# A change to a kernel

A Trainium2 kernel in raw Bass. Each change is traced through the code before it is run; then its result is given, and at the end why.

## The inputs

From the reference program:

~~~python
kernel_name = 'mk_seq_postln_d1_jaxref_r8_65ff3b'
~~~

The reference program's inputs, by name, type and shape:

~~~text
L0_attn_hidden_states: float32 [2, 1024, 128]
L0_attn_Wq: float32 [128, 128]
L0_attn_bq: float32 [128]
L0_attn_Wk: float32 [128, 128]
L0_attn_bk: float32 [128]
L0_attn_Wv: float32 [128, 128]
L0_attn_bv: float32 [128]
L0_ffn_ln1_g: float32 [128]
L0_ffn_ln1_b: float32 [128]
L0_ffn_ln2_g: float32 [128]
L0_ffn_ln2_b: float32 [128]
L0_ffn_wq: float32 [128, 128]
L0_ffn_bq: float32 [128]
L0_ffn_wk: float32 [128, 128]
L0_ffn_bk: float32 [128]
L0_ffn_wv: float32 [128, 128]
L0_ffn_bv: float32 [128]
L0_ffn_wo: float32 [128, 128]
L0_ffn_bo: float32 [128]
L0_ffn_gate_w: float32 [128, 8]
L0_ffn_gate_b: float32 [8]
L0_ffn_w1: float32 [8, 128, 512]
L0_ffn_b1: float32 [8, 512]
L0_ffn_w2: float32 [8, 512, 128]
L0_ffn_b2: float32 [8, 128]
~~~

## The kernel

This version passes the check below. Parts that the changes do not touch are left out, as marked.

~~~python
from contextlib import ExitStack
import numpy as np
import concourse.bass as bass
from concourse import mybir
ALU = mybir.AluOpType
ACT = mybir.ActivationFunctionType
AX_X = mybir.AxisListType.X
F32 = mybir.dt.float32
I32 = mybir.dt.int32
BF16 = mybir.dt.bfloat16
P = 128
B, SEQ, HS = 2, 1024, 128
H, D = 16, 8
BLK = 64
TT = SEQ // P
G = B * TT
E, F = 8, 512
FC = F // P
PAIRS = H // 2
UNITS = B * PAIRS
# ... lines 21 to 27 left out
SCALE = float(np.float32(1.0 / np.sqrt(D)))
EPS = 1e-5
ROOT_STEPS = 3
NQ = 4
ROWS6 = 6 * D
ROWS9 = ROWS6 + 3
# ... lines 34 to 40 stand in the diff
    return BLK * {0: 0, SEQ // BLK - 1: 1, 1: SEQ // BLK - 1}.get(i, i)
def heads_of(u):
    p, odd = divmod(u % PAIRS, 2)
    return 4 * p + odd, 4 * p + 2 + odd
class Layer:
# ... lines 46 to 56 stand in the diff
    L.kinds = ["full"]
# ... lines 58 to 75 stand in the diff
    def single_v(h, e, j, col):
        o = j // 2 * P
        return [(h, j % 2, e, (col, BLK), "upp", block_col(2 * j - 1) // P, o),
                (h, j % 2, e, (col, BLK), "low", block_col(2 * j + 2) // P, o + BLK)]
    t1, t6 = block_col(2) // P, block_col(13) // P
    first = [dict(n=512, mms=[(ALL, i * P, (t * P, P), (0, 1, 0, P)) for i, t in enumerate(range(4 * s, 4 * s + 4))])
             for s in range(2)]
    odd = dict(n=512, mms=[(ALL, 0, (0, P), (P, 4, 2 * P, P))])
    even = dict(n=512, mms=[(ALL, 0, (0, P), (2 * P, 3, 2 * P, P)),
# ... lines 85 to 87 left out
                            (UPP, 448, (block_col(1), BLK), (t7 + BLK, 1, 0, BLK))])
    own = dict(n=512, mms=[(ALL, (j - 1) * P, (j * P, P), (j * P, 1, 0, P)) for j in range(1, 5)])
    rest = dict(n=512, mms=[(ALL, (j - 5) * P, (j * P, P), (j * P, 1, 0, P)) for j in (5, 6)] +
# ... lines 91 to 96 stand in the diff
        dict(last=1, mms=both(lambda h: [(h, 0, 0, (0, P), "full", 0, 0), (h, 1, 1, (0, 512), "full", 0, 0)] +
                              [(h, 0, 0, (t * P, P), "full", t, 0) for t in range(1, 4)])),
        dict(last=3, mms=both(lambda h: [(h, 0, 2, (0, P), "full", 4, 0), (h, 1, 3, (384, BLK), "low", TT - 1, 384),
# ... lines 100 to 103 left out
        dict(last=4, mms=both(lambda h: [(h, j % 2, 4, ((j - 1) * P, P), "full", j, j // 2 * P) for j in range(1, 5)])),
        dict(last=5, mms=both(lambda h: [(h, j % 2, 5, ((j - 5) * P, P), "full", j, j // 2 * P) for j in (5, 6)] +
                              [x for a, b_ in ((1, 2), (3, 4))
                               for pair in zip(single_v(h, 5, a, 2 * P + (a - 1) * BLK),
                                               single_v(h, 5, b_, 2 * P + (b_ - 1) * BLK)) for x in pair])),
        dict(last=6, mms=both(lambda h: [x for pair in zip(single_v(h, 6, 5, 0), single_v(h, 6, 6, BLK)) for x in pair]))]
    L.kinds = ["full", "low", "upp"]
    return L
def mark_ends(L):
    flat = [(g, i, m[:2]) for g, gr in enumerate(L.av_groups) for i, m in enumerate(gr["mms"])]
    first, final = {}, {}
    for g, i, key in flat:
        first.setdefault(key, (g, i))
        final[key] = (g, i)
    for g, gr in enumerate(L.av_groups):
        gr["mms"] = [m + (first[m[:2]] == (g, i), final[m[:2]] == (g, i)) for i, m in enumerate(gr["mms"])]
    return L
QKV_STEPS = [("XT", 0, 0), ("XT", 1, 2)] + \
# ... lines 122 to 128 left out
NORM_STEPS = [("RES", 0, 0)] + [("SUM", (0, i), 4 + i) for i in range(TT // 2)] + [("ROOT", 0, 8)] + \
    [("SCALE", (0, i), 13 + i) for i in range(TT // 2)] + [("SUM", (1, i), 17 + i) for i in range(TT // 2)] + \
    [("ROOT", 1, 21)] + [("SCALE", (1, i), 26 + i) for i in range(TT // 2)] + [("AFFINE", 0, 29), ("AFFINE", 1, 32)]
POST_STEPS = [("CT", 0, 0), ("CT", 1, 2), ("WO", 0, 4), ("WO", 1, 6)] + \
# ... lines 133 to 202 stand in the diff
        def pb(name, shape, dt=F32):
            return ctx.enter_context(nc.psum_tensor(name, shape, dt))
        def sem(name):
            return ctx.enter_context(nc.semaphore(name))
        X = sb("X", [P, G, HS])
        X1 = sb("X1", [P, G, HS])
        CTX = sb("CTX", [P, TT, B, H * D])
        XT = sb("XT", [P, G * P])
        HN2 = sb("HN2", [P, G, ROW])
        VST = sb("VST", [P, TT, B, H * D])
        QS = sb("QS", [P, B, NSLOT, 2, SEQ], BF16)
        QKT = sb("QKT", [P, NQ, 2, SEQ], BF16)
        TQ = [sb(f"TQ{i}", [P, 512]) for i in range(4)]
        WRAW = sb("WRAW", [P, 3, HS])
        WQKV = sb("WQKV", [P, 3 * HS])
        WF = sb("WF", [P, 3 * HS])
        BQK = sb("BQK", [P, 2, 2])
        BV = sb("BV", [P, 2, HS])
        WO = sb("WO", [P, HS])
# ... lines 222 to 224 left out
        B1R = sb("B1R", [E * FC, P])
        IDF = sb("IDF", [P, P])
# ... lines 227 to 233 stand in the diff
        OS = sb("OS", [P, 512])
        RS = sb("RS", [P, 32])
# ... lines 236 to 263 left out
        XSB = QKT[:].rearrange("p i w t -> p (i w t)").bitcast(F32)[:, 0:SLOTS * ROW].rearrange("p (s n) -> p s n", n=ROW)
# ... lines 265 to 267 left out
        HT = [work[:, o + i * F:o + (i + 1) * F] for i in range(ROUND)]
# ... lines 269 to 271 left out
        WC = [free[:, (E + i) * WEXP:(E + i + 1) * WEXP] for i in range(2)] + \
# ... lines 273 to 275 left out
        ID1 = [sb(f"ID1{i}", [P, 1], mybir.dt.uint32) for i in range(ROUND)]
        MOE = CTX[:].rearrange("p t b c -> p (t b) c")
# ... lines 278 to 299 stand in the diff
        s_res = sem("s_res"); s_newton = sem("s_newton"); s_aff = sem("s_aff")
        s_woe = sem("s_woe"); s_oh = sem("s_oh"); s_xt = sem("s_xt"); s_xte = sem("s_xte")
        s_count = sem("s_count"); s_pos = sem("s_pos"); s_zero = sem("s_zero"); s_zeroed = sem("s_zeroed")
        s_tri = sem("s_tri"); s_jc = sem("s_jc"); s_we = sem("s_we"); s_scat = sem("s_scat")
        s_xs = [sem(f"s_xs{i}") for i in range(SLOTS // 8)]
        s_wc = sem("s_wc"); s_h = sem("s_h"); s_hte = sem("s_hte"); s_ids = sem("s_ids")
        s_y = sem("s_y"); s_ye = sem("s_ye"); s_id = sem("s_id")
        s_back = [sem(f"s_back{i}") for i in range(ROUND)]; s_moe = [sem(f"s_moe{b}") for b in range(B)]
        s_fin = sem("s_fin"); s_fin1 = sem("s_fin1")
# ... lines 309 to 329 stand in the diff
            w, half = k
            return 2 * half + (1 - w)
        def part(b, w, slot, half):
            return QS[:, b, slot, w, half * 512:(half + 1) * 512]
# ... lines 334 to 336 left out
        def root_steps(eng, ops, s, count, v, y, t):
            for i in range(ROOT_STEPS):
                for j, ins in enumerate((lambda: ops.tensor_tensor(t, y, y, ALU.mult),
# ... lines 340 to 342 left out
                    ins().then_inc(s, 1)
                    eng.wait_ge(s, count + 4 * i + j + 1)
        block = ctx.enter_context(nc.Block())
        @block.sync
        def _(sp):
# ... lines 348 to 366 left out
            sp.dma_start(GB[:], gate_b.partition_broadcast(P)).then_inc(s_small, 16)
            for i, v in enumerate((ln1_g, ln1_b, ln2_g, ln2_b, fbo)):
                sp.dma_start(ROWS[:, i, :], v.partition_broadcast(P)).then_inc(s_small, 16)
            sp.dma_start(B1R[:], b1.rearrange("e (c f) -> (e c) f", f=P)).then_inc(s_small, 16)
            sp.wait_ge(s_zero, 1)
# ... lines 372 to 374 left out
            def do(kind, li, u, k):
                v = UNITS * li + u
                if kind == "LOAD":
                    b = u // PAIRS
                    if u % PAIRS == 0:
                        if (li, b) == (0, 0):
                            sp.wait_ge(s_first, 4 * 3)
                        else:
                            sp.wait_ge(s_split4, 6 * 4 * (2 * li + b))
# ... lines 384 to 390 stand in the diff
                                     ).then_inc(s_load[v % NQ], 16)
                if kind == "MT":
                    wait_out(sp, (kind, li, u, k))
                    for h in range(2):
                        row = 64 * h + ROWS6
                        sp.dma_start(QKT[row:row + 3, v % NQ, 0, :].rearrange("s (t q) -> s t q", t=TT),
                                     MT[v % 2][h * 3 * TT:(h + 1) * 3 * TT, :]).then_inc(s_mrow[v % 2], 16)
            for act_ in ACTS:
                do(*act_)
            for i in range(NQ):
                sp.wait_ge(s_load[i], 32 * (2 * UNITS // NQ))
            sp.dma_start(WA[:, :, 0:F], w1.rearrange("e h f -> h e f")).then_inc(s_we, 16)
# ... lines 403 to 405 left out
            sp.dma_start(WA[:, :, B2_AT:B1_AT], b2.rearrange("e n -> (e n)").partition_broadcast(P)
                         .rearrange("p (e n) -> p e n", n=HS)).then_inc(s_we, 16)
# ... lines 408 to 429 left out
        def _(pool):
# ... lines 431 to 459 left out
            def do(kind, li, u, k):
                v = UNITS * li + u
                if kind == "PJQ" and (li, u) == (0, 0):
                    w, half = k
# ... lines 464 to 467 left out
                if kind in ("P0", "P1", "P2", "P3", "P4"):
                    w, half = k
                    i = piece(li, u, k)
                    c = 6 * (4 * (2 * li + u - 1) + i)
                    hi, mid, lo = (Q_HI, Q_MID, Q_LO) if w == 0 else (K_HI, K_MID, K_LO)
# ... lines 473 to 513 left out
                if kind == "V":
                    L, b = LAYERS[li], u // PAIRS
                    if u % PAIRS == 0:
                        wait_out(pool, ("PJV", li, b, 1))
                    wait(pool, s_av, before(NAV, v - 1))
                    h0 = heads_of(u)[0]
                    src = VST[:, :, b, :].rearrange("p t (r d) -> p t r d", d=D)[:, :, h0:h0 + 3:2, :]
                    for i, kd in enumerate(L.kinds):
# ... lines 522 to 536 stand in the diff
                    pool.wait_ge(s_split, c + 2)
                    nc.gpsimd.tensor_copy(m[:, :, 1, :], r).then_inc(s_split, 1)
                    pool.wait_ge(s_split, c + 3)
                    nc.gpsimd.tensor_tensor(m[:, :, 2, :], r, m[:, :, 1, :], ALU.subtract).then_inc(s_split, 1)
# ... lines 541 to 563 left out
                    pool.indirect_dma_start(out=YS, out_offset=bass.IndirectOffsetOnAxis(ap=ID1[i][:], axis=0),
                                            in_=YT[i], in_offset=None).then_inc(s_back[i], 16)
# ... lines 566 to 573 stand in the diff
            scaled = [False]
            def do(kind, li, u, k):
                v = UNITS * li + u
                if kind == "EXP" and not scaled[0]:
                    act.wait_ge(s_small, 16 * 12)
                    nc.scalar.mul(WF[:, 0:HS], WF[:, 0:HS], SCALE).then_inc(s_wready, 1)
# ... lines 580 to 622 stand in the diff
            with act.Fori(0, SLOTS // ROUND) as r:
                for i in range(ROUND):
# ... lines 625 to 628 left out
                    nc.scalar.copy(WC[i].unsqueeze(1), WA[:, bass.ds(e, 1), :]).then_inc(s_wc, 1)
# ... lines 630 to 635 left out
        def _(dve):
            chain = [0]
            def link(ins):
                chain[0] += 1
                ins.then_inc(s_dve, 1)
                dve.wait_ge(s_dve, chain[0])
            def step(ins):
                chain[0] += 1
                ins.then_inc(s_dve, 1)
# ... lines 645 to 651 left out
            def do(kind, li, u, k):
                v = UNITS * li + u
                if kind == "PJQ" and (li, u) == (0, 0):
                    w, half = k
# ... lines 656 to 663 stand in the diff
                    nc.vector.tensor_tensor(part(u, w, lo[0], half), TQ[i][:], part(u, w, mid[0], half),
                                            ALU.subtract).then_inc(s_first, 1)
                    nc.vector.tensor_copy(part(u, w, mid[1], half), part(u, w, mid[0], half)).then_inc(s_first, 1)
                if kind == "PJV":
                    if li == 1:
# ... lines 669 to 676 stand in the diff
                    if li == 1 and k[0] == 0:
                        dve.wait_ge(s_res, u + 1)
# ... lines 679 to 681 left out
                    wait(dve, s_norm, TT * n if k[0] == 0 else TT * n - TT + 2 * k[1] + 2)
                    tiles = (2 * k[1], 2 * k[1] + 1)
# ... lines 684 to 706 left out
                if kind == "AFFINE" and (li, u) == (2, 1):
                    dve.wait_ge(s_norm, TT * (4 + u) + 4 * k + 4)
                    xb = HN2[:, TT + 4 * k:TT + 4 * k + 4, 0:HS]
                    link(nc.vector.tensor_tensor(xb, xb, ROWS[:, 2:3, :].broadcast_to([P, 4, HS]), ALU.mult))
# ... lines 711 to 752 stand in the diff
                                            cells[:, :, 0:D].rearrange("p (t r) d -> p t r d", r=4),
                                            RS[:].rearrange("p (t r) -> p t r", r=4).unsqueeze(3).broadcast_to([P, TT, 4, D]),
                                            ALU.mult).then_inc(s_dread, 1)
            for act_ in ACTS:
                do(*act_)
            wait_out(dve, ("GATE", 2, 1, 0))
# ... lines 759 to 830 left out
            for b in range(B):
                g0, g1 = b * TT, (b + 1) * TT
# ... lines 833 to 845 left out
                nc.vector.tensor_scalar(NMR[:, g0:g1], NMR[:, g0:g1], -1.0, None, ALU.mult).then_inc(s_stat, 1)
# ... lines 847 to 850 left out
        @block.tensor
        def _(pe):
# ... lines 853 to 865 stand in the diff
                if n == 1:
                    return line[:, c0:c0 + width]
                cells = line.rearrange("r (c q) -> r c q", q=width)
                i, by = c0 // width, apart // width
                return cells[:, i:i + by * (n - 1) + 1:by, :]
            def spread(ps, of):
                return ps if of[1] == 1 else ps.rearrange("p (c q) -> p c q", c=of[1])
            def do(kind, li, u, k):
                v = UNITS * li + u
                if kind == "XT":
                    if li == 0:
                        pe.wait_ge(s_x[u], 16 * 5)
                    else:
                        pe.wait_ge(s_src, 2 * u + k + 1)
# ... lines 880 to 886 stand in the diff
                    if (li, u) == (1, 0):
                        pe.wait_ge(s_wready, 3)
                        pe.wait_ge(s_small, 16 * 12)
# ... lines 890 to 957 stand in the diff
                    if k == 0:
# ... lines 959 to 965 stand in the diff
                                        PR[:, (before(NX, v) + e) % RING, h, c0:c0 + cn],
                                        start=first and v % 2 == 0, stop=final and v % 2 == 1,
                                        skip_group_check=True, tile_position=(0, r))
                    ins.then_inc(s_av, 1)
                if kind == "MT":
# ... lines 971 to 987 stand in the diff
            pe.wait_ge(s_tri, 3)
            oh = OH[:].rearrange("p g e -> p (g e)")
            pe.matmul(PO[:, 0:G * E], TRI[:], oh, start=True, stop=True).then_inc(s_count, 1)
            pe.matmul(RB[0][:, 0:G * E], ONES[:], oh, start=True, stop=True).then_inc(s_count, 1)
            pe.matmul(RB[0][:, 2 * P:2 * P + 1], TRI[:], ONES[:, 0:1], start=True, stop=True).then_inc(s_count, 1)
            for q in range(SLOTS // 4):
                pe.wait_ge(s_xs[q // 2], 16)
                wait(pe, s_xte, q - 1)
                for t in range(4):
                    ins = pe.transpose(XB[q % 2][:, t * P:(t + 1) * P], XSB[:, 4 * q + t, 0:HS], IDF[:])
                ins.then_inc(s_xt, 1)
# ... lines 999 to 1002 left out
            with pe.Fori(0, SLOTS // ROUND) as r:
                for step_, i in MOE_ORDER:
                    n = r * ROUND + i
                    if step_ == "w1":
                        pe.wait_ge(s_wc, n + 1)
                        pe.wait_ge(s_hte, (n + 1) * FC)
                        for f in range(FC):
                            ins = pe.matmul(TB[i][:, f * P:(f + 1) * P], WC[i][:, f * P:(f + 1) * P],
                                            XST[:, bass.ds(n * P, P)], start=True, stop=True)
                        ins.then_inc(s_h, 1)
                    else:
                        pe.wait_ge(s_hte, (n + ROUND + 1) * FC)
                        pe.wait_ge(s_ye, n + 1)
                        for f in range(FC):
                            ins = pe.matmul(YB[i], HT[i][:, f * P:(f + 1) * P],
# ... lines 1018 to 1024 left out
def kernel(**inputs):
# ... lines 1026 to 1031 left out
    for name in _NAMES:
        a = _np.ascontiguousarray(inputs[name])
        arrays[f"in_{name}_dram"] = a
        args.append(nc.dram_tensor(f"in_{name}_dram", a.shape, _mybir.dt.from_np(a.dtype), kind="ExternalInput").ap())
    args.append(nc.dram_tensor("out_0_dram", (B, SEQ, HS), F32, kind="ExternalOutput").ap())
# ... lines 1037 to 1039 left out
~~~

## The check

Each version is built for the chip and then run in the instruction-level simulator with its race detector on. The run must end, and the outputs must be finite and agree with the reference within bounds. A version can fail by a data race, a semaphore race, a deadlock, NaN or inf, wrong values, a read of memory that it has not written, or a refusal by the build. The simulator fills memory that was never written with NaN and refuses most reads of bytes that still belong to an earlier tile.

## Change 1, to the kernel above

~~~diff
--- before.py
+++ after.py
@@ -34,7 +34,7 @@
 NSLOT = 6
 Q_HI, Q_MID, Q_LO = (0, 1, 2), (3, 4), (5,)
 K_HI, K_MID, K_LO = (0, 3, 5), (1, 4), (2,)
-NR = 3
+NR, NE = 2, 3
 RING = 8
 ALL, LOW, UPP = (0, P), (0, BLK), (BLK, P)
 def block_col(i):
@@ -46,11 +46,11 @@
     pass
 def full_layer():
     L = Layer()
-    L.max_steps = [dict(n=512, col=(k, t), mms=[(ALL, 0, (t * P, P), (k * 512, 1, 0, 512))])
-                   for t in range(TT) for k in range(2)]
-    L.halves = TT
+    L.max_acts = [dict(tiles=(t,), n=1024, mms=[(ALL, k * 512, (t * P, P), (k * 512, 1, 0, 512)) for k in range(2)])
+                  for t in range(TT)]
     L.exp_steps = [dict(n=512, mms=[(ALL, 0, (kt * P, P), (a * P, 4, 2 * P, P))])
                    for kt in range(TT) for a in range(2)]
+    L.exp_acts = [(2 * kt, 2 * kt + 1) for kt in range(TT)]
     L.av_groups = [dict(last=2 * kt + 1,
                         mms=[(h, a, 2 * kt + a, (0, 512), "full", kt, 0) for a in range(2) for h in range(2)])
                    for kt in range(TT)]
@@ -58,18 +58,17 @@
     return L
 def block_layer():
     L = Layer()
-    L.max_steps = [dict(n=512, col=(k, 0), mms=[(ALL, 0, (0, P), (k * 512, 1, 0, 512))]) for k in range(2)]
-    for j in range(1, TT - 1):
-        L.max_steps.append(dict(n=320, col=(0, j), mms=[
-            (ALL, 0, (j * P, P), (0, 2, j * P, P)),
-            (LOW, 2 * P, (j * P, BLK), (block_col(2 * j - 1), 1, 0, BLK)),
-            (UPP, 2 * P, (j * P + BLK, BLK), (block_col(2 * j + 2), 1, 0, BLK))]))
     t7 = (TT - 1) * P
-    L.max_steps.append(dict(n=256, col=(0, TT - 1), mms=[
+    L.max_acts = [dict(tiles=(0,), n=1024, mms=[(ALL, k * 512, (0, P), (k * 512, 1, 0, 512)) for k in range(2)])]
+    for j in range(1, TT - 1, 2):
+        L.max_acts.append(dict(tiles=(j, j + 1), n=320, mms=[m for i in (0, 1) for m in [
+            (ALL, 512 * i, ((j + i) * P, P), (0, 2, (j + i) * P, P)),
+            (LOW, 512 * i + 2 * P, ((j + i) * P, BLK), (block_col(2 * (j + i) - 1), 1, 0, BLK)),
+            (UPP, 512 * i + 2 * P, ((j + i) * P + BLK, BLK), (block_col(2 * (j + i) + 2), 1, 0, BLK))]]))
+    L.max_acts.append(dict(tiles=(TT - 1,), n=256, mms=[
         (ALL, 0, (t7, P), (0, 1, 0, P)),
         (LOW, P, (t7, BLK), (block_col(13), 1, 0, P)),
         (UPP, P, (t7 + BLK, BLK), (block_col(2), 2, block_col(1) - block_col(2), BLK))]))
-    L.halves = 1
     def single(j, col):
         return [(LOW, col, (block_col(2 * j + 2), BLK), (j * P + BLK, 1, 0, BLK)),
                 (UPP, col, (block_col(2 * j - 1), BLK), (j * P, 1, 0, BLK))]
@@ -91,6 +90,7 @@
                 [m for j in range(1, 5) for m in single(j, 2 * P + (j - 1) * BLK)])
     ends = dict(n=P, mms=[m for j in (5, 6) for m in single(j, (j - 5) * BLK)])
     L.exp_steps = [first[0], odd, first[1], even, own, rest, ends]
+    L.exp_acts = [(0, 1), (2, 3), (4, 5), (6,)]
     def both(f):
         return [x for pair in zip(f(0), f(1)) for x in pair]
     L.av_groups = [
@@ -133,70 +133,75 @@
     [("SUM", (0, i), 8 + i) for i in range(TT // 2)] + [("ROOT", 0, 12)] + \
     [("SCALE", (0, i), 17 + i) for i in range(TT // 2)] + [("AFFINE", 0, 20), ("AFFINE", 1, 23), ("NT", 0, 26),
                                                            ("NT", 1, 28), ("GATE", 0, 31)]
-MAX_LEN = (9.0, 20.5)
+UNIT_LEN = (9.0, 19.2)
 LEAD = 7.0
 START = 17.0
 def between(steps, li, b, t0, pace=1.0):
     return [(t0 + pace * t, 9, kind, li, b, k) for kind, k, t in steps]
 def plan(layers):
-    max_at, exp_at = [], []
+    beats, max_at = [], []
     t = START
     for v in range(2 * UNITS):
+        n = 2 * len(layers[v // UNITS].max_acts)
         max_at.append(t)
-        t += MAX_LEN[v // UNITS]
+        beats += [t + i * UNIT_LEN[v // UNITS] / n for i in range(n)]
+        t += UNIT_LEN[v // UNITS]
     max_at.append(t)
-    for v in range(2 * UNITS):
-        exp_at.append(max_at[v + 1] + LEAD)
-    exp_at.append(exp_at[-1] + 17.0)
-    acts = []
+    beats += [t + 1.1 * i for i in range(60)]
+    acts, exp_at, exp_end, i = [], [], [], 0
     for v in range(2 * UNITS):
         li, u = divmod(v, UNITS)
         L = layers[li]
-        n = len(L.max_steps)
-        pace = MAX_LEN[li] / n
-        acts += [(max_at[v] + m * pace, 3, "MAX", li, u, m) for m in range(n)]
+        n = 2 * len(L.max_acts)
+        acts += [(max_at[v] + j * UNIT_LEN[li] / n, 3, "MAX", li, u, divmod(j, 2)) for j in range(n)]
         acts += [(max_at[v] - (6.0 if u % PAIRS else 1.0), 7, "LOAD", li, u, 0)]
-        acts += [(max_at[v + 1] + 0.5, 2, "CB", li, u, 0), (max_at[v + 1] + 0.6, 2, "MS", li, u, 0),
-                 (max_at[v + 1] + 3.2, 4, "MT", li, u, 0)]
-        n = len(L.exp_steps)
-        pace = min((exp_at[v + 1] - exp_at[v]) / n, 1.6)
-        acts += [(exp_at[v] + e * pace, 1, "EXP", li, u, e) for e in range(n)]
-        acts += [(exp_at[v] + gr["last"] * pace + 2.6, 5, "AV", li, u, g) for g, gr in enumerate(L.av_groups)]
-        end = exp_at[v] + L.av_groups[-1]["last"] * pace + 2.6
-        acts += [((exp_at[v - 2] + (exp_at[v - 1] - exp_at[v - 2]) + 4.5) if v > 1 else 2.0 + v, 8, "V", li, u, 0)]
+        acts += [(max_at[v + 1] + 0.6, 2, "MS", li, u, 0), (max_at[v + 1] + 2.6, 2, "MT", li, u, 0)]
+        first = min(j for j, at in enumerate(beats) if at >= max_at[v + 1] + LEAD - 0.5)
+        i = max(i, first + first % 2)
+        exp_at.append(beats[i])
+        ready = {}
+        for j, steps in enumerate(L.exp_acts):
+            for h in (1, 0):
+                acts.append((beats[i], 4, "EXP", li, u, (j, h)))
+                i += 1
+            for e in steps:
+                ready[e] = beats[i + 1] + 0.4
+        acts += [(ready[gr["last"]], 5, "AV", li, u, g) for g, gr in enumerate(L.av_groups)]
+        exp_end.append(ready[L.av_groups[-1]["last"]] + 0.2)
         if u % 2:
-            acts += [(end + 0.5, 6, "OE", li, u // 2, 0), (end + 2.2, 6, "OT", li, u // 2, 0)]
+            acts += [(exp_end[v] + 0.5, 6, "OE", li, u // 2, 0), (exp_end[v] + 2.2, 6, "OT", li, u // 2, 0)]
+    for v in range(2 * UNITS):
+        li, u = divmod(v, UNITS)
+        acts += [(exp_end[v - 2] + 0.1 if v > 1 else 2.0 + v, 8, "V", li, u, 0)]
     acts += between(FIRST_STEPS, 0, 0, 0)
     acts += between(QKV_STEPS, 0, 1, START + 12, 1.1)
-    acts += between(NORM_STEPS, 1, 0, exp_at[PAIRS] + 4.5, 0.65)
-    acts += between(QKV_STEPS, 1, 0, exp_at[PAIRS] + 27, 0.8)
-    acts += between(NORM_STEPS, 1, 1, exp_at[UNITS] + 12, 1.5)
-    acts += between(QKV_STEPS, 1, 1, exp_at[UNITS] + 72, 1.5)
-    acts += between(POST_STEPS, 2, 0, exp_at[UNITS + PAIRS] + 10, 1.5)
-    acts += between(POST_STEPS, 2, 1, exp_at[2 * UNITS] + 100, 1)
+    acts += between(NORM_STEPS, 1, 0, exp_end[PAIRS - 1] + 2.5, 0.65)
+    acts += between(QKV_STEPS, 1, 0, exp_end[PAIRS - 1] + 25, 0.8)
+    acts += between(NORM_STEPS, 1, 1, exp_end[UNITS - 1] + 4, 1.5)
+    acts += between(QKV_STEPS, 1, 1, exp_end[UNITS - 1] + 64, 1.5)
+    acts += between(POST_STEPS, 2, 0, exp_end[UNITS + PAIRS - 1] + 4, 1.5)
+    acts += between(POST_STEPS, 2, 1, exp_end[2 * UNITS - 1] + 100, 1)
     acts.sort(key=lambda a: a[:2])
-    for kind in ("MAX", "EXP", "AV", "MT", "V", "OE", "OT", "LOAD"):
-        mine = [a[3:] for a in acts if a[2] == kind]
-        assert mine == sorted(mine), kind
     return [a[2:] for a in acts]
+BY_DVE = ("MAX", "MT", "OT", "PJV", "WO", "GATE")
 BY_ACT = ("XT", "CT", "NT", "PJQ")
-RINGED = ("MAX", "MT", "OT", "XT", "PJQ", "PJV", "CT", "WO", "NT", "GATE")
-def ring_table(acts):
-    table, order, count = {}, [], {"act": 0, "dve": 0}
-    for kind, li, u, k in acts:
-        if kind not in RINGED:
-            continue
-        for h in range(2 if kind == "MAX" else 1):
-            by = "act" if kind in BY_ACT and (kind, li, u) != ("PJQ", 0, 0) else "dve"
-            count[by] += 1
-            table[kind, li, u, k, h] = (len(order), by, count[by])
-            order.append((by, count[by]))
-    return table, order
+def ring_tables(acts, layers):
+    dve, act = {}, {}
+    for key in acts:
+        kind, li, u, k = key
+        if kind == "EXP":
+            for e in layers[li].exp_acts[k[0]]:
+                act[kind, li, u, (e, k[1])] = len(act)
+        elif kind in BY_DVE or key[:3] == ("PJQ", 0, 0):
+            dve[key] = len(dve)
+        elif kind in BY_ACT:
+            act[key] = len(act)
+    return dve, act
 def build(nc, x, Wq, bq, Wk, bk, Wv, bv, ln1_g, ln1_b, ln2_g, ln2_b, fwq, fbq, fwk, fbk, fwv, fbv, fwo, fbo,
           gate_w, gate_b, w1, b1, w2, b2, out):
     LAYERS = [mark_ends(block_layer()), mark_ends(full_layer())]
     ACTS = plan(LAYERS)
-    TABLE, ORDER = ring_table(ACTS)
+    DRING, ARING = ring_tables(ACTS, LAYERS)
     with ExitStack() as ctx:
         def sb(name, shape, dt=F32):
             return ctx.enter_context(nc.sbuf_tensor(name, shape, dt))
@@ -227,7 +232,7 @@
         IDB = sb("IDB", [P, P], BF16)
         VB = [sb(f"VB{i}", [P, 3, TT, 2, 32]) for i in range(2)]
         PR = sb("PR", [P, RING, 2, 512])
-        NM = [sb(f"NM{i}", [P, 2, 2, TT]) for i in range(2)]
+        NM = [sb(f"NM{i}", [P, 2, TT]) for i in range(2)]
         NRM = [sb(f"NRM{i}", [P, 2, TT]) for i in range(2)]
         MS = [sb(f"MS{i}", [P, 2, 3, TT], BF16) for i in range(2)]
         MT = [sb(f"MT{i}", [6 * TT, P], BF16) for i in range(2)]
@@ -278,22 +283,22 @@
         ZERO = work[:, 0:8 * ROW]
         XS = nc.dram_tensor("sorted_rows", (SLOTS * P, ROW), F32).ap()
         YS = nc.dram_tensor("results", (ROUND * P + G * P, HS), F32).ap()
-        EX = [pb(f"EX{i}", [P, 2, 512]) for i in range(2)]
-        RB = [pb(f"RB{i}", [P, 512]) for i in range(NR)]
+        EX = [pb(f"EX{i}", [P, 512]) for i in range(NE)]
+        RB = [pb(f"RB{i}", [P, 1024]) for i in range(NR)]
         PO = pb("PO", [P, 512])
-        YB = [EX[0][:, 0, 0:HS], EX[0][:, 1, 0:HS], EX[1][:, 0, 0:HS], EX[1][:, 1, 0:HS]]
-        TB = [RB[0], PO, RB[1], RB[2]]
-        XB = [EX[0][:, i, :] for i in range(2)]
+        YB = [EX[0][:, 0:HS], EX[1][:, 0:HS], EX[2][:, 0:HS], PO[:, 0:HS]]
+        TB = [RB[i][:, k * 512:(k + 1) * 512] for i in range(NR) for k in range(2)]
+        XB = [EX[i][:] for i in range(2)]
         s_x = [sem(f"s_x{b}") for b in range(B)]; s_w = sem("s_w"); s_b = sem("s_b")
         s_ones = sem("s_ones"); s_small = sem("s_small"); s_out = sem("s_out")
         s_ident = sem("s_ident"); s_init = sem("s_init"); s_const = sem("s_const"); s_rank = sem("s_rank")
         s_wt = sem("s_wt"); s_wready = sem("s_wready"); s_bscaled = sem("s_bscaled")
         s_src = sem("s_src")
-        s_fill = sem("s_fill"); s_dread = sem("s_dread"); s_aread = sem("s_aread")
+        s_dfill = sem("s_dfill"); s_dread = sem("s_dread"); s_afill = sem("s_afill"); s_aread = sem("s_aread")
         s_hi = sem("s_hi"); s_first = sem("s_first"); s_split4 = sem("s_split4")
         s_load = [sem(f"s_load{i}") for i in range(NQ)]
-        s_cb = sem("s_cb"); s_split = sem("s_split"); s_mrow = [sem(f"s_mrow{i}") for i in range(2)]
-        s_sc = sem("s_sc"); s_exp = sem("s_exp"); s_v = sem("s_v")
+        s_split = sem("s_split"); s_mrow = [sem(f"s_mrow{i}") for i in range(2)]
+        s_v = sem("s_v")
         s_av = sem("s_av"); s_oe = sem("s_oe"); s_rs = sem("s_rs")
         s_dve = sem("s_dve")
         s_var = sem("s_var"); s_stat = sem("s_stat"); s_norm = sem("s_norm")
@@ -309,21 +314,25 @@
         NX = [len(L.exp_steps) for L in LAYERS]
         NAV = [len(L.av_groups) for L in LAYERS]
         NKD = [len(L.kinds) for L in LAYERS]
-        NMX = [len(L.max_steps) for L in LAYERS]
+        LAST_MAX = [(len(L.max_acts) - 1, 1) for L in LAYERS]
+        LAST_EXP = [(len(L.exp_steps) - 1, 0) for L in LAYERS]
         def before(per, v):
             return per[0] * min(v, UNITS) + per[1] * max(v - UNITS, 0)
-        def ring(key, h=0):
-            return TABLE[key + (h,)][0]
         def wait(eng, s, value):
             if value > 0:
                 eng.wait_ge(s, value)
-        def wait_out(eng, key, h=0):
-            _, by, count = TABLE[key + (h,)]
-            eng.wait_ge(s_aread if by == "act" else s_dread, count)
-        def filled(eng, key, h=0):
-            n = ring(key, h)
-            eng.wait_ge(s_fill, n + 1)
-            return RB[n % NR]
+        def wait_out(eng, key):
+            if key in DRING:
+                eng.wait_ge(s_dread, DRING[key] + 1)
+            else:
+                eng.wait_ge(s_aread, ARING[key] + 1)
+        def wait_filled(eng, key):
+            if key in DRING:
+                eng.wait_ge(s_dfill, DRING[key] + 1)
+            else:
+                eng.wait_ge(s_afill, ARING[key] + 1)
+        def bank(key):
+            return RB[DRING[key] % NR] if key in DRING else EX[ARING[key] % NE]
         def av_group_of(li, e):
             return [i for i, gr in enumerate(LAYERS[li].av_groups) if gr["last"] >= e][0]
         def piece(li, b, k):
@@ -384,7 +393,8 @@
                     if v < NQ:
                         sp.wait_ge(s_ones, 2)
                     else:
-                        sp.wait_ge(s_sc, before(NX, v - NQ + 1))
+                        old = (v - NQ) // UNITS
+                        wait_filled(sp, ("EXP", old, (v - NQ) % UNITS, LAST_EXP[old]))
                     for h, head in enumerate(heads_of(u)):
                         sp.dma_start(QKT[64 * h:64 * h + ROWS6, v % NQ, :, :].rearrange("r w t -> r (w t)"),
                                      QS[head * D:(head + 1) * D, b, :, :, :].rearrange("d s w t -> d (s w t)")
@@ -522,15 +532,14 @@
                         lo, hi = {"full": ALL, "low": LOW, "upp": UPP}[kd]
                         nc.gpsimd.tensor_copy(VB[v % 2][lo:hi, i, :, :, 16 * (v % 2):16 * (v % 2) + D],
                                               src[lo:hi]).then_inc(s_v, 1)
-                        if lo == 0 and i + 1 < len(L.kinds) or lo:
+                        if len(L.kinds) > 1:
                             pool.wait_ge(s_v, before(NKD, v) + i + 1)
                 if kind == "MS":
-                    a, r, m = NM[v % 2][:, 0], NRM[v % 2][:], MS[v % 2]
+                    a, r, m = NM[v % 2][:], NRM[v % 2][:], MS[v % 2]
                     c = 4 * v
-                    pool.wait_ge(s_cb, v + 1)
+                    wait_out(pool, ("MAX", li, u, LAST_MAX[li]))
                     if v > 1:
-                        before2 = divmod(v - 2, UNITS)
-                        pool.wait_ge(s_fill, ring(("MT",) + before2 + (0,)) + 1)
+                        wait_filled(pool, ("MT",) + divmod(v - 2, UNITS) + (0,))
                     nc.gpsimd.tensor_copy(m[:, :, 0, :], a).then_inc(s_split, 1)
                     pool.wait_ge(s_split, c + 1)
                     nc.gpsimd.tensor_tensor(r, a, m[:, :, 0, :], ALU.subtract).then_inc(s_split, 1)
@@ -566,8 +575,8 @@
         @block.scalar
         def _(act):
             act.wait_ge(s_wt, 3)
-            nc.scalar.mul(WQKV[:, 0:HS], EX[0][:, 0, 0:HS], SCALE).then_inc(s_wready, 1)
-            nc.scalar.copy(WQKV[:, HS:3 * HS], EX[0][:, 0, HS:3 * HS]).then_inc(s_wready, 1)
+            nc.scalar.mul(WQKV[:, 0:HS], EX[2][:, 0:HS], SCALE).then_inc(s_wready, 1)
+            nc.scalar.copy(WQKV[:, HS:3 * HS], EX[2][:, HS:3 * HS]).then_inc(s_wready, 1)
             act.wait_ge(s_b, 16 * 6)
             nc.scalar.mul(BQK[:, :, 0:1], BQK[:, :, 0:1], SCALE).then_inc(s_bscaled, 1)
             act.wait_ge(s_bscaled, 1)
@@ -580,43 +589,47 @@
                     act.wait_ge(s_zeroed, 16 * (SLOTS // 8))
                     scaled[0] = True
                 if kind in ("XT", "CT", "NT"):
-                    ps = filled(act, (kind, li, u, k))
+                    ps = bank((kind, li, u, k))
+                    wait_filled(act, (kind, li, u, k))
                     q = 2 * u + k
                     nc.scalar.copy(XT[:, q * 512:(q + 1) * 512], ps[:]).then_inc(s_aread, 1)
                 if kind == "PJQ":
-                    ps = filled(act, (kind, li, u, k))
+                    ps = bank((kind, li, u, k))[:, 0:512]
+                    wait_filled(act, (kind, li, u, k))
                     w, half = k
                     i = piece(li, u, k)
                     bias = BQK[:, li, w:w + 1]
                     if (li, u) == (0, 0):
-                        nc.scalar.activation(part(u, w, (Q_HI, K_HI)[w][0], half), ps[:], ACT.Identity,
+                        nc.scalar.activation(part(u, w, (Q_HI, K_HI)[w][0], half), ps, ACT.Identity,
                                              bias=bias).then_inc(s_hi, 1)
                     else:
                         n = 4 * (2 * li + u - 1) + i
                         if n >= 4:
                             act.wait_ge(s_split4, 6 * (n - 4) + 4)
-                        nc.scalar.activation(TQ[i][:], ps[:], ACT.Identity, bias=bias).then_inc(s_aread, 1)
+                        nc.scalar.activation(TQ[i][:], ps, ACT.Identity, bias=bias).then_inc(s_aread, 1)
                 if kind == "EXP":
-                    L = LAYERS[li]
-                    n = L.exp_steps[k]["n"]
-                    e = before(NX, v) + k
-                    act.wait_ge(s_sc, e + 1)
-                    if e >= RING:
-                        old = e - RING
-                        ov = old // NX[0] if old < UNITS * NX[0] else UNITS + (old - UNITS * NX[0]) // NX[1]
-                        act.wait_ge(s_av, before(NAV, ov) + av_group_of(ov // UNITS, old - before(NX, ov)) + 1)
-                    nc.scalar.activation(PR[:, e % RING, :, 0:n], EX[e % 2][:, :, 0:n], ACT.Exp).then_inc(s_exp, 1)
+                    j, h = k
+                    for e in LAYERS[li].exp_acts[j]:
+                        n = LAYERS[li].exp_steps[e]["n"]
+                        at = before(NX, v) + e
+                        if at >= RING:
+                            old = at - RING
+                            ov = old // NX[0] if old < UNITS * NX[0] else UNITS + (old - UNITS * NX[0]) // NX[1]
+                            act.wait_ge(s_av, before(NAV, ov) + av_group_of(ov // UNITS, old - before(NX, ov)) + 1)
+                        key = (kind, li, u, (e, h))
+                        wait_filled(act, key)
+                        nc.scalar.activation(PR[:, at % RING, h, 0:n], bank(key)[:, 0:n], ACT.Exp).then_inc(s_aread, 1)
                 if kind == "OE":
                     pair = UNITS // 2 * li + u
                     act.wait_ge(s_av, before(NAV, 2 * pair + 2))
                     if pair:
-                        act.wait_ge(s_fill, ring(("OT",) + divmod(pair - 1, UNITS // 2) + (0,)) + 1)
+                        wait_filled(act, ("OT",) + divmod(pair - 1, UNITS // 2) + (0,))
                     nc.scalar.copy(OS[:], PO[:]).then_inc(s_oe, 1)
             for act_ in ACTS:
                 do(*act_)
             act.wait_ge(s_wt, 4)
             nc.scalar.copy(WA[:, :, B1_AT:WEXP],
-                           EX[1][:, 0, 0:E * FC].rearrange("p (e c) -> p e c", e=E)).then_inc(s_wready, 1)
+                           EX[1][:, 0:E * FC].rearrange("p (e c) -> p e c", e=E)).then_inc(s_wready, 1)
             act.wait_ge(s_pos, 3)
             act.wait_ge(s_wready, 4)
             act.wait_ge(s_we, 16 * (2 + FC))
@@ -656,8 +669,9 @@
                     i = piece(li, u, k)
                     hi, mid, lo = (Q_HI, Q_MID, Q_LO) if w == 0 else (K_HI, K_MID, K_LO)
                     dve.wait_ge(s_hi, i + 1)
-                    ps = filled(dve, (kind, li, u, k))
-                    nc.vector.scalar_tensor_tensor(TQ[i][:], ps[:], BQK[:, li, w:w + 1], part(u, w, hi[0], half),
+                    ps = bank((kind, li, u, k))[:, 0:512]
+                    wait_filled(dve, (kind, li, u, k))
+                    nc.vector.scalar_tensor_tensor(TQ[i][:], ps, BQK[:, li, w:w + 1], part(u, w, hi[0], half),
                                                    ALU.add, ALU.subtract).then_inc(s_dread, 1)
                     wait_out(dve, (kind, li, u, k))
                     link(nc.vector.tensor_copy(part(u, w, mid[0], half), TQ[i][:]))
@@ -669,8 +683,9 @@
                         dve.wait_ge(s_v, NKD[0] * PAIRS * (u + 1))
                     if (li, u, k) == (0, 0, 0):
                         dve.wait_ge(s_b, 16 * 6)
-                    ps = filled(dve, (kind, li, u, k))
-                    nc.vector.tensor_tensor(VST[:, 4 * k:4 * k + 4, u, :], ps[:].rearrange("p (t c) -> p t c", t=4),
+                    ps = bank((kind, li, u, k))[:, 0:512]
+                    wait_filled(dve, (kind, li, u, k))
+                    nc.vector.tensor_tensor(VST[:, 4 * k:4 * k + 4, u, :], ps.rearrange("p (t c) -> p t c", t=4),
                                             BV[:, li:li + 1, :].broadcast_to([P, 4, HS]), ALU.add).then_inc(s_dread, 1)
                 if kind == "SUM":
                     src, n = (X, X1)[k[0]], 2 * u + k[0]
@@ -711,42 +726,43 @@
                     nc.vector.tensor_tensor(xb, xb, ROWS[:, 3:4, :].broadcast_to([P, 4, HS]), ALU.add).then_inc(s_src, 1)
                 if kind == "WO":
                     g0 = u * TT + 4 * k
-                    ps = filled(dve, (kind, li, u, k))
-                    nc.vector.tensor_tensor(X[:, g0:g0 + 4, :], ps[:].rearrange("p (t c) -> p t c", t=4),
+                    ps = bank((kind, li, u, k))[:, 0:512]
+                    wait_filled(dve, (kind, li, u, k))
+                    nc.vector.tensor_tensor(X[:, g0:g0 + 4, :], ps.rearrange("p (t c) -> p t c", t=4),
                                             X1[:, g0:g0 + 4, :], ALU.add).then_inc(s_dread, 1)
                     wait_out(dve, (kind, li, u, k))
                     nc.vector.tensor_tensor(X[:, g0:g0 + 4, :], X[:, g0:g0 + 4, :],
                                             ROWS[:, 4:5, :].broadcast_to([P, 4, HS]), ALU.add).then_inc(s_woe, 1)
                 if kind == "GATE":
-                    ps = filled(dve, (kind, li, u, k))
+                    ps = bank((kind, li, u, k))
+                    wait_filled(dve, (kind, li, u, k))
                     nc.vector.tensor_tensor(LG[:, u * TT:(u + 1) * TT, :],
                                             ps[:, 0:TT * E].rearrange("p (g e) -> p g e", e=E),
                                             GB[:].unsqueeze(1).broadcast_to([P, TT, E]), ALU.add).then_inc(s_dread, 1)
                 if kind == "MAX":
-                    st = LAYERS[li].max_steps[k]
-                    kh, t = st["col"]
-                    for h in range(2):
-                        if k == 0 and h == 0:
-                            wait(dve, s_split, 4 * (v - 1))
-                        ps = filled(dve, (kind, li, u, k), h)
-                        nc.vector.tensor_reduce(NM[v % 2][:, kh, h, t:t + 1], ps[:, 0:st["n"]], AX_X, ALU.max,
-                                                negate=True).then_inc(s_dread, 1)
-                if kind == "CB":
-                    L = LAYERS[li]
-                    wait_out(dve, ("MAX", li, u, NMX[li] - 1), 1)
-                    m = NM[v % 2][:, :, :, 0:L.halves]
-                    nc.vector.tensor_tensor(m[:, 0], m[:, 0], m[:, 1], ALU.min).then_inc(s_cb, 1)
+                    m, h = k
+                    st = LAYERS[li].max_acts[m]
+                    if k == (0, 0):
+                        wait(dve, s_split, 4 * (v - 1))
+                    n, tiles = st["n"], st["tiles"]
+                    ps = bank((kind, li, u, k))
+                    ps = ps[:, 0:n] if len(tiles) == 1 else ps[:].rearrange("p (t c) -> p t c", t=2)[:, :, 0:n]
+                    wait_filled(dve, (kind, li, u, k))
+                    nc.vector.tensor_reduce(NM[v % 2][:, h, tiles[0]:tiles[-1] + 1], ps, AX_X, ALU.max,
+                                            negate=True).then_inc(s_dread, 1)
                 if kind == "MT":
-                    ps = filled(dve, (kind, li, u, k))
+                    ps = bank((kind, li, u, k))
+                    wait_filled(dve, (kind, li, u, k))
                     wait(dve, s_mrow[v % 2], 32 * (v // 2))
                     nc.vector.tensor_copy(MT[v % 2][:], ps[:].bitcast(BF16)[0:6 * TT, 0:P]).then_inc(s_dread, 1)
                 if kind == "OT":
                     pair = UNITS // 2 * li + u
                     b, p = divmod(u, PAIRS // 2)
-                    ps = filled(dve, (kind, li, u, k))
+                    ps = bank((kind, li, u, k))[:, 0:512]
+                    wait_filled(dve, (kind, li, u, k))
                     if pair:
                         wait_out(dve, ("OT",) + divmod(pair - 1, UNITS // 2) + (0,))
-                    cells = ps[:].rearrange("p (r d) -> p r d", d=16)
+                    cells = ps.rearrange("p (r d) -> p r d", d=16)
                     nc.vector.reciprocal(RS[:], cells[:, :, D]).then_inc(s_rs, 1)
                     dve.wait_ge(s_rs, pair + 1)
                     nc.vector.tensor_tensor(CTX[:, :, b, 4 * p * D:4 * (p + 1) * D].rearrange("p t (r d) -> p t r d", d=D),
@@ -853,13 +869,15 @@
             pe.wait_ge(s_ident, 2)
             pe.wait_ge(s_w, 16 * 3)
             for i in range(3):
-                pe.transpose(EX[0][:, 0, i * P:(i + 1) * P], WRAW[:, i, :], IDF[:]).then_inc(s_wt, 1)
-            def claim(key, h=0):
-                n = ring(key, h)
-                if n >= NR:
-                    by, count = ORDER[n - NR]
-                    pe.wait_ge(s_aread if by == "act" else s_dread, count)
-                return RB[n % NR]
+                pe.transpose(EX[2][:, i * P:(i + 1) * P], WRAW[:, i, :], IDF[:]).then_inc(s_wt, 1)
+            def claim(key):
+                if key in DRING:
+                    wait(pe, s_dread, DRING[key] - NR + 1)
+                else:
+                    wait(pe, s_aread, ARING[key] - NE + 1)
+                return bank(key)
+            def filling(key):
+                return s_dfill if key in DRING else s_afill
             def columns(v, h, w, rows, of):
                 c0, n, apart, width = of
                 line = QKT[64 * h:64 * h + rows, v % NQ, w, :]
@@ -880,7 +898,7 @@
                     ps = claim((kind, li, u, k))
                     for t in range(4):
                         ins = pe.transpose(ps[:, t * P:(t + 1) * P], X[:, u * TT + 4 * k + t, :], IDF[:])
-                    ins.then_inc(s_fill, 1)
+                    ins.then_inc(filling((kind, li, u, k)), 1)
                 if kind in ("PJQ", "PJV"):
                     if (li, u) == (0, 0):
                         pe.wait_ge(s_wready, 2)
@@ -890,68 +908,42 @@
                     W = (WQKV, WF)[li]
                     half = k[1] if kind == "PJQ" else k
                     wait_out(pe, ("XT", li, u, half))
-                    ps = claim((kind, li, u, k))
+                    ps = claim((kind, li, u, k))[:, 0:512]
                     g0 = u * TT + 4 * half
                     if kind == "PJQ":
-                        ins = pe.matmul(ps[:], W[:, k[0] * HS:(k[0] + 1) * HS], XT[:, g0 * P:(g0 + 4) * P],
+                        ins = pe.matmul(ps, W[:, k[0] * HS:(k[0] + 1) * HS], XT[:, g0 * P:(g0 + 4) * P],
                                         start=True, stop=True)
                     else:
                         for t in range(4):
                             ins = pe.matmul(ps[:, t * P:(t + 1) * P], XT[:, (g0 + t) * P:(g0 + t + 1) * P],
                                             W[:, 2 * HS:3 * HS], start=True, stop=True)
-                    ins.then_inc(s_fill, 1)
+                    ins.then_inc(filling((kind, li, u, k)), 1)
                 if kind == "CT":
                     wait_out(pe, ("OT", 1, PAIRS // 2 * (u + 1) - 1, 0))
                     ps = claim((kind, li, u, k))
                     for t in range(4):
                         ins = pe.transpose(ps[:, t * P:(t + 1) * P], CTX[:, 4 * k + t, u, :], IDF[:])
-                    ins.then_inc(s_fill, 1)
+                    ins.then_inc(filling((kind, li, u, k)), 1)
                 if kind == "WO":
                     wait_out(pe, ("CT", li, u, k))
                     ps = claim((kind, li, u, k))
                     for t in range(4):
                         g = u * TT + 4 * k + t
                         ins = pe.matmul(ps[:, t * P:(t + 1) * P], XT[:, g * P:(g + 1) * P], WO[:], start=True, stop=True)
-                    ins.then_inc(s_fill, 1)
+                    ins.then_inc(filling((kind, li, u, k)), 1)
                 if kind == "NT":
                     pe.wait_ge(s_src, 4 + 2 * u + k + 1)
                     ps = claim((kind, li, u, k))
                     for t in range(4):
                         ins = pe.transpose(ps[:, t * P:(t + 1) * P], HN2[:, u * TT + 4 * k + t, 0:HS], IDF[:])
-                    ins.then_inc(s_fill, 1)
+                    ins.then_inc(filling((kind, li, u, k)), 1)
                 if kind == "GATE":
                     wait_out(pe, ("NT", li, u, 1))
                     ps = claim((kind, li, u, k))
                     for t in range(TT):
                         g = u * TT + t
                         ins = pe.matmul(ps[:, t * E:(t + 1) * E], XT[:, g * P:(g + 1) * P], GW[:], start=True, stop=True)
-                    ins.then_inc(s_fill, 1)
-                if kind == "MAX":
-                    if k == 0:
-                        pe.wait_ge(s_load[v % NQ], 32 * (v // NQ + 1))
-                    st = LAYERS[li].max_steps[k]
-                    for h in range(2):
-                        ps = claim((kind, li, u, k), h)
-                        for (r0, r1), c, (l0, ln), of in st["mms"]:
-                            o = ps[r0:r1, c:c + of[1] * of[3]]
-                            ins = pe.matmul(spread(o, of), columns(v, h, 0, ROWS6, (l0, 1, 0, ln)),
-                                            columns(v, h, 1, ROWS6, of), start=True, stop=True)
-                        ins.then_inc(s_fill, 1)
-                if kind == "EXP":
-                    e = before(NX, v) + k
-                    if k == 0:
-                        pe.wait_ge(s_mrow[v % 2], 32 * (v // 2 + 1))
-                    if e == 0:
-                        pe.wait_ge(s_wready, 2)
-                    wait(pe, s_exp, e - 1)
-                    mms = LAYERS[li].exp_steps[k]["mms"]
-                    for i in range(len(mms)):
-                        for h in range(2):
-                            (r0, r1), c, (l0, ln), of = mms[i]
-                            o = EX[e % 2][r0:r1, h, c:c + of[1] * of[3]]
-                            ins = pe.matmul(spread(o, of), columns(v, h, 1, ROWS9, (l0, 1, 0, ln)),
-                                            columns(v, h, 0, ROWS9, of), start=True, stop=True)
-                    ins.then_inc(s_sc, 1)
+                    ins.then_inc(filling((kind, li, u, k)), 1)
                 if kind == "AV":
                     L = LAYERS[li]
                     gr = L.av_groups[k]
@@ -959,7 +951,7 @@
                         pe.wait_ge(s_v, before(NKD, v + 1))
                         if v % 2 == 0:
                             wait(pe, s_oe, v // 2)
-                    pe.wait_ge(s_exp, before(NX, v) + gr["last"] + 1)
+                    wait_out(pe, ("EXP", li, u, (gr["last"], 0)))
                     for h, a, e, (c0, cn), kd, t, o, first, final in gr["mms"]:
                         r = 64 * a + 32 * h
                         ins = pe.matmul(PO[r:r + 32, o:o + cn], VB[v % 2][:, L.kinds.index(kd), t, h, :],
@@ -971,17 +963,55 @@
                     pe.wait_ge(s_split, 4 * (v + 1))
                     ps = claim((kind, li, u, k))
                     pe.transpose(ps[:].bitcast(BF16)[0:6 * TT, 0:P], MS[v % 2][:].rearrange("p h s t -> p (h s t)"),
-                                 IDB[:]).then_inc(s_fill, 1)
+                                 IDB[:]).then_inc(s_dfill, 1)
                 if kind == "OT":
                     pe.wait_ge(s_oe, UNITS // 2 * li + u + 1)
                     ps = claim((kind, li, u, k))
                     for c in range(4):
                         ins = pe.transpose(ps[:, c * P:(c + 1) * P], OS[:, c * P:(c + 1) * P], IDF[:])
-                    ins.then_inc(s_fill, 1)
-            for act_ in ACTS:
-                do(*act_)
-            pe.wait_ge(s_exp, before(NX, 2 * UNITS))
-            pe.transpose(EX[1][:, 0, 0:E * FC], B1R[:], IDF[0:E * FC, 0:E * FC]).then_inc(s_wt, 1)
+                    ins.then_inc(s_dfill, 1)
+            def scores(mx, ex):
+                mms, xms = [], []
+                if mx:
+                    _, li, u, (m, h) = mx
+                    v = UNITS * li + u
+                    if (m, h) == (0, 0):
+                        pe.wait_ge(s_load[v % NQ], 32 * (v // NQ + 1))
+                    mms = LAYERS[li].max_acts[m]["mms"]
+                if ex:
+                    _, xli, xu, (j, xh) = ex
+                    xv = UNITS * xli + xu
+                    if (j, xh) == (0, 1):
+                        pe.wait_ge(s_mrow[xv % 2], 32 * (xv // 2 + 1))
+                    xms = [(e, i, mm) for e in LAYERS[xli].exp_acts[j]
+                           for i, mm in enumerate(LAYERS[xli].exp_steps[e]["mms"])]
+                for i in range(max(len(mms), len(xms))):
+                    if i < len(mms):
+                        ps = claim(mx) if i == 0 else bank(mx)
+                        (r0, r1), c, (l0, ln), of = mms[i]
+                        ins = pe.matmul(spread(ps[r0:r1, c:c + of[1] * of[3]], of), columns(v, h, 0, ROWS6, (l0, 1, 0, ln)),
+                                        columns(v, h, 1, ROWS6, of), start=True, stop=True)
+                        if i == len(mms) - 1:
+                            ins.then_inc(s_dfill, 1)
+                    if i < len(xms):
+                        e, n, ((r0, r1), c, (l0, ln), of) = xms[i]
+                        key = ("EXP", xli, xu, (e, xh))
+                        ps = claim(key) if n == 0 else bank(key)
+                        ins = pe.matmul(spread(ps[r0:r1, c:c + of[1] * of[3]], of), columns(xv, xh, 1, ROWS9, (l0, 1, 0, ln)),
+                                        columns(xv, xh, 0, ROWS9, of), start=True, stop=True)
+                        if i == len(xms) - 1 or xms[i + 1][0] != e:
+                            ins.then_inc(s_afill, 1)
+            for i, act_ in enumerate(ACTS):
+                kinds = [a[0] for a in ACTS[max(i - 1, 0):i + 2]]
+                if act_[0] == "MAX":
+                    scores(act_, ACTS[i + 1] if kinds[-1] == "EXP" and i + 1 < len(ACTS) else None)
+                elif act_[0] == "EXP":
+                    if kinds[0] != "MAX":
+                        scores(None, act_)
+                else:
+                    do(*act_)
+            pe.wait_ge(s_aread, len(ARING))
+            pe.transpose(EX[1][:, 0:E * FC], B1R[:], IDF[0:E * FC, 0:E * FC]).then_inc(s_wt, 1)
             pe.wait_ge(s_oe, UNITS)
             wait_out(pe, ("GATE", 2, 1, 0))
             pe.wait_ge(s_oh, 1)
~~~

### Trace

1. Hunks in order.
 - Constants: `NR, NE = 2, 3`.
 - Layers: `max_acts` and `exp_acts` replace `max_steps`, `halves`, `col`.
 - `plan`: beats, MAX keys (m, h), EXP keys (j, h), no CB, and the sortedness asserts removed.
 - `ring_tables`: two rings, DRING (drained by VectorE) and ARING (drained by ScalarE).
 - NM loses its halves axis. EX becomes 3 × [P,512], RB 2 × [P,1024], and YB, TB, XB are re-aliased.
 - Semaphores: `s_dfill`/`s_afill` replace `s_fill`; `s_cb`, `s_sc`, `s_exp` go.
 - LOAD, MS, the ScalarE, VectorE and TensorE bodies follow, with `scores` interleaving MAX and EXP.

2. PSUM space. EX takes 3 × 2 KiB = 3 banks, RB 2 × 4 KiB = 4 banks, PO 1, which is 8 of 8. No matmul may cross a bank. Block layer tiles (j, j+1) write at 512*i with widths 256 and 64, so columns 0-319 and 512-831. Full layer writes k*512 with n=512. All stay inside one bank. TB gives RB[0] and RB[1] halves, four banks; YB is EX0, EX1, EX2, PO. Each is a distinct bank.

3. Does a VectorE reduce over two banks work? `ps[:].rearrange("p (t c) -> p t c", t=2)[:, :, 0:n]` reduces the innermost axis and yields [P,2]; the output `NM[v % 2][:, h, tiles[0]:tiles[-1] + 1]` is [P,2]. For n=1024 the slice is `ps[:, 0:1024]`, output [P,1]. The Trainium skill notes that trn2 can read several PSUM banks in one instruction. Block tiles are 0, (1,2), (3,4), (5,6), 7, so five acts and all 8 NM columns written; full layer has eight.

4. Max layout against the removed CB. Before, two halves of tile 0 were combined by min of negated maxima; now one reduce over 1024 columns does it. MS reads `NM[v % 2][:]` as [P,2,TT], matching NRM. MS waits `wait_out(pool, ("MAX", li, u, LAST_MAX[li]))`, s_dread at the final MAX with key (len-1, 1). VectorE increments in program order, so that covers all MAXs of v if they sit in order. The overwrite of NM for v+2 needs MS v finished: `wait(dve, s_split, 4 * (v - 1))` at k == (0,0), and 4(v-1) covers unit v-2. That closes.

5. Does each engine visit its ring in ACTS order? `do` runs over ACTS on ScalarE and VectorE; DRING numbers are ACTS order. For EXP, ARING numbers e in `exp_acts[j]` order for each (j,h), as ScalarE drains. TensorE deviates: `scores(act_, ACTS[i + 1] ...)` pairs a MAX with the directly following EXP, and that EXP is then skipped since `kinds[0] == "MAX"`. It fills DRING and ARING in order still, as nothing lies between the two. At i=0, `ACTS[0:2]` makes kinds[0] the act itself; an EXP there would only meet "EXP", so it would be run. At the last i, kinds[-1] is the act itself; the extra bound guards it.

6. s_aread counts. Increments on ScalarE: XT/CT/NT, PJQ except (0,0), and each EXP e. PJQ (0,0) on ScalarE increments `s_hi` and is in DRING through `key[:3] == ("PJQ", 0, 0)`, drained by VectorE's `s_dread`. OE increments s_oe only. Count equals len(ARING). On VectorE: PJQ00, PJV, WO, GATE, MAX, MT, OT each one s_dread. OT's increment sits on the `tensor_tensor` while the reciprocal increments s_rs; one. Matches BY_DVE.

7. PJQ (0,0) is read by both ScalarE and VectorE in the same bank: VectorE waits `s_hi, i + 1` before its read, and ScalarE waits wait_filled before its own. `dve.wait_ge(s_hi, i + 1)` with ScalarE in order over pieces; `piece` gives 2*half + (1-w), so order must be half 0: w=1, w=0, as in the passing version. FIRST_STEPS is unchanged.

8. claim: `wait(pe, s_dread, DRING[key] - NR + 1)`: slot n needs the drain of n-2, count n-1 = n-NR+1. n=2 waits 1: right. For NE: n=3 waits 1: right. Initial use of EX[2] by WRAW transposes: ScalarE reads `EX[2][:, 0:HS]`. The first ARING key to use EX[2] is number 2. FIRST XT for u=0 k=0,1 take 0 and 1; PJQ/PJV (0,0) go to DRING. Number 2 would come from the next XT (b=1) or EXP, at START+12, and TensorE has already passed `pe.wait_ge(s_wready, 2)` at PJQ (0,0). Both copies increment s_wready, so EX[2] is free. Closed. XT (0,0) uses EX[0], EX[1], disjoint.

9. Does interleaving in `scores` break accumulation bits? Every score matmul is start=True, stop=True; several share a bank on different columns or partitions, as before. LOW and UPP write different quadrants. Clearing bits never alters data. Different heads use row groups 0 and 64: with columns on partitions 64*h, rows 54 or 57. Two unordered matmuls of different row tiles of one tiling mode into one bank and quadrant would collide in PSUM. Each MAX act has one h in its RB buffer; each EXP has one xh in its EX bank. MAX h and EXP xh: EXP runs h order (1, 0), MAX (0, 1), so paired rows differ, but the banks differ too. Successive fills of one bank wait for a drain. Fine.

10. Deadlock across claim order inside `scores`. With a MAX and an EXP act of two steps, the MAX fill fires after its last mms; claim of EXP key n==0 of step 2 may wait for ScalarE to drain ARING-3. Does that drain wait on TensorE work later? EXP's `at - RING` waits for s_av of an old AV group. RING 8; AV for e is emitted after (j,0) at `beats[i+1] + 0.4`. For unit v the PR slot at e is shared by both heads, so step e needs AV of e-8. Each act j takes two beats and, but for the last, (6,), spans two steps in the block layer; ready is two beats after pair end start + .4. With exp_acts j covering steps 2j,2j+1, AV for these goes out after about the next act's first beats; e-8 is four or five acts back. In TensorE order AV is well ahead. AV group "last" requires only steps ≤ last, and `ready[gr["last"]]` places AV after that EXP. ScalarE fills PR before AV waits `wait_out(pe, ("EXP", li, u, (gr["last"], 0)))`; h=1 precedes h=0 for the same e, and ARING order puts (e,1) before (e,0). In act j: order is (j,1) steps both, then (j,0) both. Good.

11. Full layer ready: `beats[i + 1]` after both heads. With i post-increment, beats[i+1] is two beats after the h=0 beat; that index exists because of 60 tail beats. Last unit: EXP from max_at + LEAD ≈ 6.5/1.1 → beat 6, plus 16 beats; if i lags, the lag is bounded since both consume 2*8 (full) per unit; block needs 8 of 10 beats, so no lag builds. 60 suffices.

12. Timing order on MT to EXP: MS at +0.6 and MT at +2.6, EXP at ≥ +6.5, LOAD 6 ahead, or 1 for the first unit of each b. MT of sync DMA: MRow, then EXP (j,xh)==(0,1) waits s_mrow, first head order 1. LOAD reuse: v-NQ's last EXP filled, `wait_filled(sp, ("EXP", old, ..., (len-1, 0)))`, the final step and h=0, last in ARING for that unit. Last exp_act of the block is (6,), so (6,0) is last. MT's reuse of QKT rows 54-56 goes with the LOAD of v. MAX reads of v-4 were issued earlier than its EXPs, and TensorE matmuls complete in order. MT row write waits `wait_out` of MT, after MS, after MAX; the previous unit's EXP reads precede LOAD. Rows differ in any case.

13. Removed asserts and units overlapping: is EXP order sorted? exp first beat of v+1 uses i = max(i, …), so monotone; EXPs of v precede v+1. AV for v: ready ≤ next beats. AV of v's last act has ready beats[i+1]+0.4 with the next unit's starting at beats[i] or later; two units' AVs stay in order because v+1's are at least two beats later. V for v at exp_end[v-2]+0.1, after AV of v-2; Pool waits `before(NAV, v - 1)`. AV of v waits s_v; V is well earlier. OE at exp_end+0.5, and AV of the next even unit waits s_oe: block beat is 0.9, so next first ready ≥ beats ≈ 2 beats past the earlier ready; if EXPs are contiguous, the next unit's group last=1 ready comes after four more... with j=0 consuming two beats, ready is 1.8 beyond the earlier ready. OE lies at 0.7 past the earlier ready, before it. OT at 2.4 past may follow that AV; OT does not gate PO, OE does. Fine.

14. Does OT read of ps after claim reach a cycle? OE waits `wait_filled(act, OT of pair-1)`, long before. XT for layer 2 waits s_src; NORM RES starts at exp_end+2.5 and reads CTX after OT at exp_end+2.2. PJV li=1 waits s_v `NKD[0]*PAIRS*(u+1)`, i.e. V of units before 64(u+1). For b=0, V of unit 63 is at exp_end[61]+0.1, earlier. For b=1, similarly. The V of the layer-1 unit 128 waits PJV (1,0), at exp_end[63]+25 plus, and its V at exp_end[126]. Fine.

15. `wait_out(pe, ("XT", li, u, half))` counts s_aread: PJQ at XT+ steps. The ScalarE prior items in ARING complete without PJQ. `pool.wait_ge(s_v, ...)` covers every kind when more than one: `before(NKD, v) + i + 1`, exact. Full: NKD=1, no wait, writes of v and v+2 use one VB buffer, guarded by s_av.

16. Tail. `pe.wait_ge(s_aread, len(ARING))` then B1R transposed into EX[1]; ScalarE reads it after s_wt 4. XB EX[0], EX[1]: the transposes for q=1 write EX[1], and ScalarE's read of it precedes `s_wready, 4`, which gates later ScalarE work; whether the left-out lines order TensorE by s_we, s_pos and s_xs lies in left-out lines: s_xs follows scatter, gated on s_we or s_wready unseen. The old XB lay in EX[0] only, while B1 used EX[1]; the new one overlaps. The chain: `pe.wait_ge(s_xs[q // 2], 16)` comes after the sorting on VectorE and the scatter DMA, not visibly after ScalarE's copy. If nothing links them, a race detector would see TensorE writing EX[1] for q=1 against ScalarE's read. TensorE's `wait(pe, s_xte, q - 1)` is 0 at q=1, so no wait there.

17. Can some line link it? `pe.wait_ge(s_oe, UNITS)`, GATE and `s_oh` are VectorE or earlier ScalarE work. `s_tri, 3` comes from unseen lines. ScalarE then waits `s_pos, 3` and `s_wready, 4`, the second on its own copy; s_pos comes after s_count. The evacuation of XB (s_xte) by ScalarE or VectorE is unseen. If ScalarE increments s_zero, s_jc or s_tri after the copy, order holds; nothing printed shows it. The former text kept XB off the bank holding B1's transpose, and YB used EX[1] only behind s_ye and s_hte. The printed lines after the copy show ScalarE next waiting `s_pos, 3` and `s_we`; its later increments include s_wc, too late for q=1.

18. Weighing. Rings, counts, banks and plan close. The riskiest new access is `XB = [EX[i][:] for i in range(2)]`, whose q=1 transposes overwrite EX[1] with ScalarE's read of B1's transpose as an earlier reader; the printed order is s_wt 4 → copy → s_wready, and no printed TensorE wait covers s_wready 4. Timing in practice leaves a whole gate, sort and scatter between them, and left-out lines may order it. The visible lines neither close nor establish a race, and everything else closes. The forecast is a pass, with the data race on EX[1] as the leading alternative.

Verdict before the run: it passes the check (chance of passing: 62 in 100).

### Result

The version failed with a data race.

~~~text
PsumBankConflict: PSUM bank conflict (core 0): PE WRITE(EX1) and the earlier Activation READ(EX1) both use PSUM bank 1, partitions 0-31, and nothing orders them: the earlier instruction is Activation instruction #789 and engine PE is only synchronized with Activation instructions through #788.
Prior Instruction I-3574 : ACT TensorCopy wait:S[s_wt]>=4 out=[dt.float32@QS_set+1152:[[12288, 128], [1156, 8], [1, 4]]] in=[dt.float32@EX1_set:[[512, 128], [1, 32]]]  update:S[s_wready]++1
Current Instruction I-11631 :  PE Matmult wait:S[s_xs0]>=16 out=[dt.float32@EX1_set:[[512, 128], [1, 128]]] in=[dt.float32@IDF_set:[[128, 128], [1, 128]], dt.float32@QKT_set+516:[[4096, 128], [1, 128]]] start_tensor_calc=True stop_tensor_calc=True is_transpose=True tile_size=(128, 128) tile_position=(0, 0) 
~~~

## Trying a fix

Step 16 found it: Activation #789, the B1 copy that raises `s_wready`, reads EX1, while PE is synchronized through #788 only. The Matmult on EX1 is the q=1 transpose into `XB[1]`. The repair makes PE wait for that copy's count, 4.

~~~diff
--- before.py
+++ after.py
@@ -1017,4 +1017,5 @@
             pe.wait_ge(s_oh, 1)
             pe.wait_ge(s_tri, 3)
+            pe.wait_ge(s_wready, 4)
             oh = OH[:].rearrange("p g e -> p (g e)")
             pe.matmul(PO[:, 0:G * E], TRI[:], oh, start=True, stop=True).then_inc(s_count, 1)
~~~

The printed increments of `s_wready` are two for WQKV, one for WF and the fourth on the B1 copy, so count 4 orders that read before every XB write. The copy needs only `s_wt` 4, which TensorE has already issued, so no cycle forms. The later reuse of EX[2] and PO as `YB` rests partly on left-out waits; a hidden second conflict there is the main risk. Chance of passing: 88 in 100.

The patched version passed the check.

The run bears out that ordering TensorE behind the B1 copy closes the conflict, and that YB's reuse of EX[2] and PO raised none; the patched version was not run on a chip. The wait cures the fault and keeps the ring layout. Standing ahead of the count matmuls, it gives up their possible overlap with the copy, though only the transposes into `XB[1]` need it. The forecast rests on left-out waits for YB, as it says.

## Why change 1 failed

The rule is the Trainium skill's, from its page on PSUM: no two engines may access one bank and quadrant at once, and a TensorE write that meets a ScalarE read there raises PSUM_COLLISION.

In the passing kernel both XB halves lay in EX[0] and B1's transpose in EX[1], so these lines needed no order.

On a chip the hazard is real, but gating and sorting separate the accesses; an overlap is not run.

The trace in hindsight. Step 16 reached the pair, and steps 17 and 18 let it go, supposing that a left-out line might carry the order and leaning on the time taken by gate, sort and scatter. Elapsed time orders nothing. The copy increments only s_wready, TensorE's printed waits on it in the failing version stop at 3, and the only printed wait for 4 there is ScalarE's own. The patched version gives TensorE that wait.

Step 2 checked only TB and YB, each for distinct banks within its list; it left out XB and did not compare any alias with the bank that holds B1's transpose.

Other numbers were wrong without effect on the result. ROWS6 is 48 and ROWS9 is 51, so step 9's "rows 54 or 57" and step 12's rows 54-56 should be 48 or 51, and rows 48-50 of each head. PAIRS is 8 and UNITS 16, so step 14's 64(u+1), unit 63 and unit 128 should be 8(u+1), unit 7 and unit 16, and its exp_end[61], exp_end[63] and exp_end[126] should be exp_end[5], exp_end[7] and exp_end[14]. Step 4 speaks of the two halves of tile 0 alone; that holds for the block layer, while in the full layer, where `L.halves = TT`, the removed CB combined the halves of all eight tiles. Step 12's "Rows differ in any case" is false for the EXP reads: they take `ROWS9` rows, so they include the rows 48-50 that the MT transfer writes. What orders the two is that the LOAD of v, ahead of that transfer on the same issuing engine, waits for the last EXP fill of v-4.

To carry over. When a change re-aliases PSUM banks, list every earlier access by another engine to each bank and quadrant, and find the wait or chain of waits that puts the new access after it; a long stretch of other work between them is not an order.
